# GATv2 plus mean-aggregation GNN kernel: order of the drain waits and the all-engine barrier after the first edge loop

A Trainium2 kernel in raw Bass, reviewed for correctness before it was run.

## The reference

~~~python
import numpy as np
import jax
import jax.numpy as jnp
def _softmax(x, axis=-1):
    return jax.nn.softmax(x, axis=axis)
def _gelu(x):
    return jax.nn.gelu(x, approximate=True)
def _silu(x):
    return jax.nn.silu(x)
def _sigmoid(x):
    return jax.nn.sigmoid(x)
def _layernorm(x, axis=-1, eps=1e-05):
    m = jnp.mean(x, axis=axis, keepdims=True)
    v = jnp.var(x, axis=axis, keepdims=True)
    return (x - m) / jnp.sqrt(v + eps)
def _scatter_add(tgt, idx, src, axis=0):
    return tgt.at[idx].add(src)
def _segment_sum(src, seg, n):
    return jax.ops.segment_sum(src, seg, n)
kernel_name = 'mk_gnn_preln_d2_gnn_r8_747c07'
def setup_inputs(seed: int=0):
    np.random.seed(seed)
    _w = jnp.asarray
    def _rec_inputs():
        import jax
        import jax.numpy as jnp
        _gk = jax.random.key(seed)
        x = -0.0005121 + 1.001 * jax.random.normal(jax.random.fold_in(_gk, 1), (12500, 64), jnp.float32)
        src = jax.random.randint(jax.random.fold_in(_gk, 2), (200000,), 0, 12500, jnp.int32)
        dst = jax.random.randint(jax.random.fold_in(_gk, 3), (200000,), 0, 12500, jnp.int32)
        _o = jnp.argsort(dst, stable=True)
        src = src[_o]
        dst = dst[_o]
        edge_attr_64 = 0.000102155 + 1.00015 * jax.random.normal(jax.random.fold_in(_gk, 11), (200000, 64), jnp.float32)
        return (x, src, dst, edge_attr_64)
    x, src, dst, edge_attr_64 = _rec_inputs()
    def _L0_gnn_setup():
        import jax, jax.numpy as jnp
        import numpy as np
        N, E, F, H, ED = (6250, 62500, 64, 4, 64)
        NEG_SLOPE = 0.2
        BN_EPS = 1e-05
        SM_EPS = 1e-16
        def gatv2_layer(x, edge_index, edge_attr, W_l, b_l, W_r, b_r, W_e, att, bias, gamma, beta):
            n = x.shape[0]
            x_l = (x @ W_l + b_l).reshape(n, H, F)
            x_r = (x @ W_r + b_r).reshape(n, H, F)
            src0, dst0 = (edge_index[0], edge_index[1])
            cnt = jax.ops.segment_sum(jnp.ones((edge_attr.shape[0],), x.dtype), dst0, num_segments=n)
            loop_attr = jax.ops.segment_sum(edge_attr, dst0, num_segments=n) / jnp.maximum(cnt, 1.0)[:, None]
            src = jnp.concatenate([src0, jnp.arange(n, dtype=src0.dtype)])
            dst = jnp.concatenate([dst0, jnp.arange(n, dtype=dst0.dtype)])
            ea = jnp.concatenate([edge_attr, loop_attr], axis=0)
            e_emb = (ea @ W_e).reshape(-1, H, F)
            m = jax.nn.leaky_relu(x_l[src] + x_r[dst] + e_emb, NEG_SLOPE)
            alpha = jnp.einsum('ehf,hf->eh', m, att)
            amax = jax.ops.segment_max(alpha, dst, num_segments=n)
            ex = jnp.exp(alpha - amax[dst])
            denom = jax.ops.segment_sum(ex, dst, num_segments=n)
            alpha = ex / (denom[dst] + SM_EPS)
            out = jax.ops.segment_sum(x_l[src] * alpha[..., None], dst, num_segments=n)
            out = out.mean(axis=1) + bias
            mu = out.mean(axis=0)
            var = out.var(axis=0)
            out = gamma * (out - mu) * jax.lax.rsqrt(var + BN_EPS) + beta
            return jax.nn.relu(out)
        key = jax.random.key(seed)
        ks = jax.random.split(key, 12)
        s = 1.0 / np.sqrt(F)
        se = 1.0 / np.sqrt(ED)
        return {'x': jax.random.normal(ks[0], (N, F), jnp.float32), 'edge_index': jax.random.randint(ks[1], (2, E), 0, N, jnp.int32), 'edge_attr': jax.random.normal(ks[2], (E, ED), jnp.float32), 'W_l': jax.random.normal(ks[3], (F, H * F), jnp.float32) * s, 'b_l': jnp.zeros((H * F,), jnp.float32), 'W_r': jax.random.normal(ks[4], (F, H * F), jnp.float32) * s, 'b_r': jnp.zeros((H * F,), jnp.float32), 'W_e': jax.random.normal(ks[5], (ED, H * F), jnp.float32) * se, 'att': jax.random.normal(ks[6], (H, F), jnp.float32) * s, 'bias': jnp.zeros((F,), jnp.float32), 'gamma': jnp.ones((F,), jnp.float32), 'beta': jnp.zeros((F,), jnp.float32)}
    _L0_gnn_all = _L0_gnn_setup()
    _L0_gnn_in = {k: v for k, v in _L0_gnn_all.items() if k in ('W_l', 'b_l', 'W_r', 'b_r', 'W_e', 'att', 'bias', 'gamma', 'beta')}
    del _L0_gnn_all
    def _L1_gnn_setup():
        import jax, jax.numpy as jnp
        import numpy as np
        N_NODES = 12500
        N_EDGES = 150000
        DIM_IN = 64
        DIM_OUT = 64
        key = jax.random.key(seed)
        k_x, k_e, k_wl, k_wr = jax.random.split(key, 4)
        x = jax.random.normal(k_x, (N_NODES, DIM_IN), dtype=jnp.float32)
        edge_index = jax.random.randint(k_e, (2, N_EDGES), 0, N_NODES, dtype=jnp.int64)
        scale = 1.0 / np.sqrt(DIM_IN)
        w_l = jax.random.uniform(k_wl, (DIM_OUT, DIM_IN), dtype=jnp.float32, minval=-scale, maxval=scale)
        w_r = jax.random.uniform(k_wr, (DIM_OUT, DIM_IN), dtype=jnp.float32, minval=-scale, maxval=scale)
        b = jnp.zeros((DIM_OUT,), dtype=jnp.float32)
        return {'x': x, 'edge_index': edge_index, 'w_l': w_l, 'w_r': w_r, 'b': b}
    _L1_gnn_all = _L1_gnn_setup()
    _L1_gnn_in = {k: v for k, v in _L1_gnn_all.items() if k in ('w_l', 'w_r', 'b')}
    del _L1_gnn_all
    return {'x': x, 'src': src, 'dst': dst, 'edge_attr_64': edge_attr_64, 'L0_gnn_W_l': _L0_gnn_in['W_l'], 'L0_gnn_b_l': _L0_gnn_in['b_l'], 'L0_gnn_W_r': _L0_gnn_in['W_r'], 'L0_gnn_b_r': _L0_gnn_in['b_r'], 'L0_gnn_W_e': _L0_gnn_in['W_e'], 'L0_gnn_att': _L0_gnn_in['att'], 'L0_gnn_bias': _L0_gnn_in['bias'], 'L0_gnn_gamma': _L0_gnn_in['gamma'], 'L0_gnn_beta': _L0_gnn_in['beta'], 'L1_gnn_w_l': _L1_gnn_in['w_l'], 'L1_gnn_w_r': _L1_gnn_in['w_r'], 'L1_gnn_b': _L1_gnn_in['b']}
def reference(x, src, dst, edge_attr_64, L0_gnn_W_l, L0_gnn_b_l, L0_gnn_W_r, L0_gnn_b_r, L0_gnn_W_e, L0_gnn_att, L0_gnn_bias, L0_gnn_gamma, L0_gnn_beta, L1_gnn_w_l, L1_gnn_w_r, L1_gnn_b):
    import jax
    import jax.numpy as jnp
    def _L0_gnn_ref(x, edge_index, edge_attr, W_l, b_l, W_r, b_r, W_e, att, bias, gamma, beta):
        import jax, jax.numpy as jnp
        import numpy as np
        N, E, F, H, ED = (6250, 62500, 64, 4, 64)
        NEG_SLOPE = 0.2
        BN_EPS = 1e-05
        SM_EPS = 1e-16
        def gatv2_layer(x, edge_index, edge_attr, W_l, b_l, W_r, b_r, W_e, att, bias, gamma, beta):
            n = x.shape[0]
            x_l = (x @ W_l + b_l).reshape(n, H, F)
            x_r = (x @ W_r + b_r).reshape(n, H, F)
            src0, dst0 = (edge_index[0], edge_index[1])
            cnt = jax.ops.segment_sum(jnp.ones((edge_attr.shape[0],), x.dtype), dst0, num_segments=n)
            loop_attr = jax.ops.segment_sum(edge_attr, dst0, num_segments=n) / jnp.maximum(cnt, 1.0)[:, None]
            src = jnp.concatenate([src0, jnp.arange(n, dtype=src0.dtype)])
            dst = jnp.concatenate([dst0, jnp.arange(n, dtype=dst0.dtype)])
            ea = jnp.concatenate([edge_attr, loop_attr], axis=0)
            e_emb = (ea @ W_e).reshape(-1, H, F)
            m = jax.nn.leaky_relu(x_l[src] + x_r[dst] + e_emb, NEG_SLOPE)
            alpha = jnp.einsum('ehf,hf->eh', m, att)
            amax = jax.ops.segment_max(alpha, dst, num_segments=n)
            ex = jnp.exp(alpha - amax[dst])
            denom = jax.ops.segment_sum(ex, dst, num_segments=n)
            alpha = ex / (denom[dst] + SM_EPS)
            out = jax.ops.segment_sum(x_l[src] * alpha[..., None], dst, num_segments=n)
            out = out.mean(axis=1) + bias
            mu = out.mean(axis=0)
            var = out.var(axis=0)
            out = gamma * (out - mu) * jax.lax.rsqrt(var + BN_EPS) + beta
            return jax.nn.relu(out)
        return gatv2_layer(x, edge_index, edge_attr, W_l, b_l, W_r, b_r, W_e, att, bias, gamma, beta)
    def _L1_gnn_ref(x, edge_index, w_l, w_r, b):
        import jax, jax.numpy as jnp
        import numpy as np
        N_NODES = 12500
        N_EDGES = 150000
        DIM_IN = 64
        DIM_OUT = 64
        src = edge_index[0]
        dst = edge_index[1]
        n = x.shape[0]
        msgs = x[src]
        summed = jax.ops.segment_sum(msgs, dst, num_segments=n)
        deg = jax.ops.segment_sum(jnp.ones((msgs.shape[0],), dtype=x.dtype), dst, num_segments=n)
        mean_aggr = summed / jnp.maximum(deg, 1.0)[:, None]
        out = mean_aggr @ w_l.T + x @ w_r.T + b
        return out
    edge_index = jnp.stack([src, dst])
    h = jnp.maximum(_layernorm(x, axis=-1), 0.0)
    x = x + _L0_gnn_ref(h, edge_index, edge_attr_64, L0_gnn_W_l, L0_gnn_b_l, L0_gnn_W_r, L0_gnn_b_r, L0_gnn_W_e, L0_gnn_att, L0_gnn_bias, L0_gnn_gamma, L0_gnn_beta)
    h = jnp.maximum(_layernorm(x, axis=-1), 0.0)
    x = x + _L1_gnn_ref(h, edge_index, L1_gnn_w_l, L1_gnn_w_r, L1_gnn_b)
    return x
_drawn_inputs = setup_inputs
def setup_inputs(seed=0):
    import zlib
    import numpy as np
    out = dict(_drawn_inputs(seed))
    spreads = {'L0_gnn_b_l': (0.0, 0.463),
     'L0_gnn_b_r': (0.0, 0.458),
     'L0_gnn_bias': (0.0, 0.8),
     'L0_gnn_gamma': (1.0, 0.2),
     'L0_gnn_beta': (0.0, 0.1),
     'L1_gnn_b': (0.0, 0.1)}
    factors = {}
    for name, (base, spread) in spreads.items():
        noise = np.random.default_rng([zlib.crc32(name.encode()), seed]).standard_normal(out[name].shape)
        drawn = base * np.exp(spread * noise) if base else spread * noise
        out[name] = jnp.asarray(drawn.astype(out[name].dtype))
    for name, factor in factors.items():
        out[name] = (out[name] * factor).astype(out[name].dtype)
    return out
~~~

## The kernel before

This version failed with a semaphore race:

~~~text
SemaphoreRace: SP (I-3059) waits for semaphore $138 st1 >= 16 but is not ordered after Pool (I-1726) (decremented it to 0), which can make it false again: on hardware the wait may pass before that, after it, or never.
~~~

~~~python
import numpy as np
N, E, F, H = 12500, 200000, 64, 4
NB = 98
NP = NB * 128
NT = 1563
NS = 1664
G = 32
NIT = NS // G
NHALF = NS // 16
WC = 66
MC = H * WC
AC = 265
CH = NS * 128 // 32
BIGNEG = -1.0e30
def build(nc, x, src_t, dst_t, dfirst, ea, w_l, b_l, w_r, b_r, w_e, rep, bias, v_l, v_r, cst, trow, out):
    import concourse.bass as bass
    from concourse import mybir
    f32, i32 = mybir.dt.float32, mybir.dt.int32
    ALU, ACT, AX = mybir.AluOpType, mybir.ActivationFunctionType, mybir.AxisListType
    ds = bass.ds
    V, A, P, Q, S = nc.vector, nc.scalar, nc.tensor, nc.gpsimd, nc.sync
    def sb(name, shape, dt=f32):
        return nc.alloc_sbuf_tensor(name, shape, dt).ap()
    def dram(name, shape, dt=f32):
        return nc.dram_tensor(name, shape, dt, kind="Internal").ap()
    BIG = sb("BIG", [128, 98 * AC + 16])
    AL = sb("AL", [128, NS * 4])
    LM = sb("LM", [128, NS * 4])
    X0, SCR = BIG[:, 12000:12000 + NB * F], BIG[:, 18300:18300 + NB * F]
    X = AL[:, 0:NB * F]
    C = sb("C", [128, 128 + 128 + 13 + 1])
    ident, iota, sidx, padm = C[:, 0:128], C[:, 128:256], C[:, 256:269], C[:, 269:270]
    Wz = sb("Wz", [128, MC])
    Wzs = sb("Wzs", [128, MC])
    Wr = sb("Wr", [65, MC])
    Wb = sb("Wb", [1, 2, MC])
    a8 = sb("a8", [128, MC])
    REP = sb("REP", [128, 256 + 192])
    W2 = sb("W2", [128, F])
    Wl2 = sb("Wl2", [128, 2, F])
    Wb5 = sb("Wb5", [5, F])
    ones = sb("ones", [1, 128])
    allone = sb("allone", [128, 128])
    zall = sb("zall", [128, 16, 2, F])
    zo = sb("zo", [128, 2, 256])
    tmp = sb("tmp", [128, 2, MC])
    oh = sb("oh", [128, 3, 128])
    mS = sb("mS", [128, 2, 16], i32)
    mR = sb("mR", [128, 2, 16])
    bT = sb("bT", [1, NS], i32)
    eT = sb("eT", [1, NS], i32)
    sm = sb("sm", [128, 16, NB])
    rb = sb("rb", [128, 8, AC])
    exst = sb("exst", [128, 2, 64])
    PS = nc.alloc_psum_tensor("PS", [128, 8, 512], f32).ap()
    hD = dram("hD", [NP, F])
    h2D = dram("h2D", [NP, F])
    keyD = dram("keyD", [1, NS * 128 + 2])
    metaS = dram("metaS", [NHALF, 128, 16], i32)
    metaR = dram("metaR", [NHALF, 128, 16])
    tabD = dram("tabD", [2, NS], i32)
    hsD = dram("hsD", [NS // 4, 128, 4 * F])
    eaD = dram("eaD", [128, NB * F])
    class Tick:
        def __init__(self, name):
            self.s, self.n = nc.alloc_semaphore(name), 0
        def on(self, ins, k=1):
            ins.then_inc(self.s, k)
            self.n += k
            return ins
        def wait(self, *engines):
            for e in engines:
                e.wait_ge(self.s, self.n)
    def take(eng, sem, k=1):
        eng.wait_ge(sem, k).then_inc(sem, -k)
    sv, sa, sp, sg = Tick("sv"), Tick("sa"), Tick("sp"), Tick("sg")
    nsem = [0]
    def dsem():
        nsem[0] += 1
        return Tick(f"d{nsem[0]}")
    def dma(eng, o, i, t):
        t.on(eng.dma_start(o, i), 16)
    def v(ins):
        sv.on(ins)
        sv.wait(V)
    def barrier():
        nc.all_engine_barrier()
    def bc(ap, shape):
        return ap.to_broadcast(shape)
    dW, dC, dX, dT = dsem(), dsem(), dsem(), dsem()
    X03, X3 = (t.rearrange("p (b f) -> p b f", f=F) for t in (X0, X))
    dma(S, X03, x.rearrange("(b p) f -> p b f", p=128), dX)
    dma(A, C, cst, dC)
    dma(A, bT[0:1, 0:NT], dfirst, dT)
    TR = LM[0:1, 0:NT]
    dma(A, TR, trow, dT)
    def by_head(t, rows):
        return t[rows, :].rearrange("p (h c) -> p h c", c=WC)
    Wz4, Wr4 = by_head(Wz, slice(0, 128)), by_head(Wr, slice(0, 65))
    a84 = by_head(a8, slice(0, 128))
    Wb4 = Wb.rearrange("p t (h c) -> p t h c", c=WC)
    dma(S, REP, rep, dW)
    dma(S, Wz4[0:64, :, 0:F], w_l.rearrange("k (h f) -> k h f", f=F), dW)
    dma(S, Wz4[64:128, :, 0:F], w_e.rearrange("k (h f) -> k h f", f=F), dW)
    dma(S, Wr4[0:64, :, 0:F], w_r.rearrange("k (h f) -> k h f", f=F), dW)
    dma(S, Wb4[:, 0, :, 0:F], b_l.rearrange("(o h f) -> o h f", o=1, f=F), dW)
    dma(S, Wb4[:, 1, :, 0:F], b_r.rearrange("(o h f) -> o h f", o=1, f=F), dW)
    dma(S, W2[0:64, :], v_l, dW)
    dma(S, W2[64:128, :], v_r, dW)
    for h in range(H):
        dma(S, Wl2[(h % 2) * 64:(h % 2) * 64 + 64, h // 2, :], w_l[:, h * F:(h + 1) * F], dW)
    dma(S, Wb5[0:4, :], b_l.rearrange("(h f) -> h f", f=F), dW)
    dma(S, Wb5[4:5, :], bias.rearrange("(o f) -> o f", o=1), dW)
    sg.on(Q.memset(ones, 1.0))
    sg.on(Q.memset(allone, 1.0))
    sg.on(Q.memset(rb[:, :, 264:265], 1.0))
    sg.on(Q.memset(a84[:, :, 64:65], 1.0))
    sg.on(Q.memset(a84[:, :, 65:66], -1.0))
    pad = zall[0:1, 0, 0, 0:1]
    sg.on(Q.memset(pad, -5.0))
    dK = dsem()
    sg.wait(S)
    dma(S, keyD[:, 0:1], pad, dK)
    dma(S, keyD[:, NS * 128 + 1:NS * 128 + 2], pad, dK)
    TB, CMP = BIG[:, 0:2048], BIG[:, 2048:2048 + NT]
    dT.wait(V)
    dC.wait(V, P)
    prow, fbi = LM[0:1, 1600:1600 + NT], eT[0:1, 0:NT]
    v(V.tensor_scalar(fbi, bT[0:1, 0:NT], 7, None, ALU.arith_shift_right))
    v(V.tensor_copy(prow, fbi))
    v(V.tensor_tensor(prow, prow, TR, ALU.add))
    v(V.memset(prow[:, 0:1], 0.0))
    sv.wait(P)
    sg.wait(P)
    for c in range(4):
        w = min(512, NT - 512 * c)
        sp.on(P.matmul(PS[:, c, 0:w], ones, prow[:, 512 * c:512 * c + w], start=True, stop=True))
    sp.wait(A)
    for c in range(4):
        w = min(512, NT - 512 * c)
        sa.on(A.copy(TB[:, 512 * c:512 * c + w], PS[:, c, 0:w]))
    sa.wait(V)
    cnt, bst, b128, eoff, bcl = (sm[:, i, 0:13] for i in range(5))
    for k in range(13):
        v(V.tensor_scalar(CMP, TB[:, 0:NT], sidx[:, k:k + 1], None, ALU.is_le))
        v(V.tensor_reduce(cnt[:, k:k + 1], CMP, AX.X, ALU.add))
    v(V.tensor_scalar(cnt, cnt, -1.0, None, ALU.add))
    v(V.tensor_tensor(bst, sidx, cnt, ALU.subtract))
    v(V.tensor_scalar(b128, bst, 128.0, None, ALU.mult))
    v(V.tensor_scalar(bcl, bst, float(NB - 1), None, ALU.min))
    v(V.tensor_scalar(eoff, cnt, 128.0, float(E - 128), ALU.mult, ALU.min))
    tI = sb("tI", [128, 3, 13], i32)
    v(V.tensor_copy(tI[:, 0, :], cnt))
    v(V.tensor_copy(tI[:, 1, :], bcl))
    v(V.tensor_copy(tI[:, 2, :], eoff))
    sv.wait(Q, S)
    dG, dB = dsem(), dsem()
    dI = AL[:, 0:NS].bitcast(i32).rearrange("p (k e) -> p k e", e=128)
    sI = AL[:, NS:2 * NS].bitcast(i32).rearrange("p (k e) -> p k e", e=128)
    for k in range(13):
        for o, t in ((dI, dst_t), (sI, src_t)):
            dG.on(Q.indirect_dma_start(o[:, k, :], None, t,
                                       bass.IndirectOffsetOnAxis(tI[:, 0, k:k + 1], 0)), 16)
    with nc.allow_non_contiguous_dma(reason="two small tables, once"):
        for r in range(2):
            dma(S, tabD[r, :].rearrange("(k p) -> p k", p=128), tI[:, 1 + r, :], dB)
    dB.wait(S)
    dma(S, bT, tabD[0:1, :], dB)
    dma(S, eT, tabD[1:2, :], dB)
    dB.wait(S, V, P)
    dG.wait(V)
    REL = BIG[:, 0:NS].rearrange("p (k e) -> p k e", e=128)
    SF = BIG[:, NS:2 * NS]
    DF = BIG[:, 2 * NS:3 * NS].rearrange("p (k e) -> p k e", e=128)
    V1, V2 = BIG[:, 3 * NS:4 * NS], BIG[:, 4 * NS:5 * NS]
    v(V.tensor_copy(SF, AL[:, NS:2 * NS].bitcast(i32)))
    v(V.tensor_copy(BIG[:, 2 * NS:3 * NS], AL[:, 0:NS].bitcast(i32)))
    for k in range(13):
        sv.on(V.tensor_scalar(REL[:, k, :], DF[:, k, :], b128[:, k:k + 1], None, ALU.subtract))
    sv.wait(V, P)
    RELf, DFf = BIG[:, 0:NS], BIG[:, 2 * NS:3 * NS]
    v(V.tensor_scalar(V1, RELf, 0.0, None, ALU.is_ge))
    v(V.scalar_tensor_tensor(V2, RELf, 127.0, V1, ALU.is_le, ALU.mult))
    v(V.scalar_tensor_tensor(V1, DFf, 1.0, V2, ALU.add, ALU.mult))
    v(V.tensor_scalar(V2, V1, -1.0, None, ALU.add))
    sv.wait(S)
    dma(S, keyD[:, 1:1 + NS * 128].rearrange("o (k p e) -> (o p) k e", p=128, e=128),
        V2.rearrange("p (k e) -> p k e", e=128), dK)
    MR, MS = BIG[:, 5 * NS:6 * NS], BIG[:, 6 * NS:7 * NS].bitcast(i32)
    for which, frm, to in ((0, RELf, MR), (1, SF, MS)):
        for k in range(13):
            bk = which * 4 + k // 4
            sp.on(P.transpose(PS[:, bk, (k % 4) * 128:(k % 4) * 128 + 128], frm[:, k * 128:k * 128 + 128], ident))
        sp.wait(V)
        for q in range(4):
            w = min(512, NS - 512 * q)
            sv.on(V.tensor_copy(to[:, 512 * q:512 * q + w], PS[:, which * 4 + q, 0:w]))
    sv.wait(S)
    dM = dsem()
    dma(S, metaR.rearrange("a p c -> p a c"), MR.rearrange("p (a c) -> p a c", c=16), dM)
    dma(S, metaS.rearrange("a p c -> p a c"), MS.rearrange("p (a c) -> p a c", c=16), dM)
    dM.wait(S)
    dK.wait(S)
    dW.wait(V, P)
    sg.wait(V)
    lin = sm[:, 5, 0:4]
    prod = tmp[:, 0, 0:256].rearrange("p (h f) -> p h f", f=F)
    attv = REP[:, 0:256].rearrange("p (h f) -> p h f", f=F)
    def extend(w4, n):
        v(V.tensor_tensor(prod[0:n], w4[:, :, 0:F], attv[0:n], ALU.mult))
        v(V.tensor_reduce(lin[0:n], prod[0:n], AX.X, ALU.add))
        v(V.tensor_scalar(w4[:, :, 64], lin[0:n], 0.2, None, ALU.mult))
        v(V.tensor_scalar(w4[:, :, 65], lin[0:n], -0.2, None, ALU.mult))
    v(V.tensor_scalar(a84[:, :, 0:F], attv, 0.8, None, ALU.mult))
    v(V.tensor_tensor(Wb4[:, 0, :, 0:F], Wb4[:, 0, :, 0:F], Wb4[:, 1, :, 0:F], ALU.add))
    extend(Wz4, 128)
    extend(Wr4[0:64], 64)
    extend(Wb4[:, 0, :, :], 1)
    v(V.tensor_copy(Wr[64:65, :], Wb[:, 0, :]))
    v(V.tensor_copy(Wzs, Wz))
    v(V.tensor_tensor(Wzs[0:64, :], Wzs[0:64, :], Wr[0:64, :], ALU.add))
    v(V.tensor_scalar(Wl2, Wl2, 0.25, None, ALU.mult))
    v(V.tensor_scalar(Wb5[0:4, :], Wb5[0:4, :], 0.25, None, ALU.mult))
    def layernorm_relu(xin, hout, scr, t0):
        s3 = scr.rearrange("p (b f) -> p b f", f=F)
        mean, var, rstd = sm[:, t0, :], sm[:, t0 + 1, :], sm[:, t0 + 2, :]
        v(V.tensor_reduce(mean, xin, AX.X, ALU.add))
        v(V.tensor_scalar(mean, mean, 1.0 / F, None, ALU.mult))
        v(V.tensor_tensor(hout, xin, bc(mean.unsqueeze(2), [128, NB, F]), ALU.subtract))
        sv.wait(A)
        sa.on(A.activation(s3, hout, ACT.Square))
        sa.wait(V)
        v(V.tensor_reduce(var, s3, AX.X, ALU.add))
        v(V.tensor_scalar(var, var, 1.0 / F, 1e-5, ALU.mult, ALU.add))
        sv.wait(A)
        sa.on(A.activation(var, var, ACT.Sqrt))
        sa.wait(V)
        v(V.reciprocal(rstd, var))
        v(V.tensor_scalar(hout, hout, 0.0, None, ALU.max))
        v(V.tensor_tensor(hout, hout, bc(rstd.unsqueeze(2), [128, NB, F]), ALU.mult))
    dX.wait(V)
    H0 = AL[:, 0:NB * F]
    H03 = H0.rearrange("p (b f) -> p b f", f=F)
    layernorm_relu(X03, H03, SCR, 8)
    sv.wait(S, P)
    dH = dsem()
    dma(S, hD.rearrange("(b p) f -> p b f", p=128), H03, dH)
    barrier()
    hT = zo.rearrange("p t c -> p (t c)")[0:65, :].rearrange("p (t c) -> p t c", c=128)
    sv.on(V.memset(hT[64:65, :, :], 1.0))
    sv.wait(P)
    xr_t, xr_c, xr_m, xr_o = [], [], [], []
    for b in range(NB):
        if b >= 2:
            P.wait_ge(sa.s, xr_c[b - 2])
        sp.on(P.transpose(PS[0:64, b % 2, 0:128], H03[:, b, :], ident))
        xr_t.append(sp.n)
        A.wait_ge(sp.s, sp.n)
        if b >= 4:
            A.wait_ge(sp.s, xr_m[b - 4])
        sa.on(A.copy(hT[0:64, b % 4, :], PS[0:64, b % 2, 0:128]))
        xr_c.append(sa.n)
        P.wait_ge(sa.s, sa.n)
        if b >= 2:
            P.wait_ge(sv.s, xr_o[b - 2])
        sp.on(P.matmul(PS[:, 2 + b % 2, 0:MC], hT[:, b % 4, :], Wr, start=True, stop=True))
        xr_m.append(sp.n)
        V.wait_ge(sp.s, sp.n)
        sv.on(V.tensor_copy(BIG[:, b * MC:(b + 1) * MC], PS[:, 2 + b % 2, 0:MC]))
        xr_o.append(sv.n)
    v(V.memset(LM, 0.0))
    dH.wait(S, Q)
    barrier()
    def sems(name, n):
        return [nc.alloc_semaphore(f"{name}{i}") for i in range(n)]
    hs, es, st, ms, mr, mf = sems("hs", 8), sems("es", 16), sems("st", 4), sems("ms", 2), sems("mr", 2), sems("mf", 2)
    ef, t_rdy, zo_rdy, oh_rdy, ea_rdy, m_rdy, dv_done, c_stt, c_acc, go = sems("p1_", 10)
    assert [q.num for q in hs] == list(range(hs[0].num, hs[0].num + 8))
    Q.inc_swdge_sem(hs, [64] * 8, mode="add")
    for q in st:
        S.sem_inc(q, 16)
    for q in mf:
        S.sem_inc(q, 1)
    S.sem_inc(ef, 16)
    S.sem_inc(dv_done, 2)
    S.sem_inc(c_acc, 1)
    barrier()
    def load_meta(i, half, src=True):
        take(S, mf[half])
        row = ds(i * 2 + half, 1)
        S.dma_start(mR[:, half, :], metaR[row, :, :].rearrange("a p c -> (a p) c")).then_inc(mr[half], 16)
        if src:
            S.dma_start(mS[:, half, :], metaS[row, :, :].rearrange("a p c -> (a p) c")).then_inc(ms[half], 16)
    def table(eng, tab, i, name, top):
        regs = [eng.alloc_register(f"{name}{j}") for j in range(G)]
        for q in range(0, G, 16):
            eng.load(regs[q:q + 16], tab[0:1, ds(i * G + q, 16)])
        return regs, top
    def value(eng, t, j):
        return eng.snap(t[0][j], donate=True, min_val=0, max_val=t[1])
    def onehot(j, sem):
        half = j // 16
        if j % 16 == 0:
            take(V, mr[half], 16)
        V.tensor_scalar(oh[:, j % 3, :], iota, mR[:, half, j % 16:j % 16 + 1], None, ALU.is_equal).then_inc(sem, 1)
    LM3 = LM
    with nc.Fori(0, NIT) as i:
        et = table(S, eT, i, "e", E - 128)
        for j in range(G):
            if j in (0, 8):
                load_meta(i, j // 8)
            take(S, ef)
            S.dma_start(zall[:, j % 16, 1, :], ea[ds(value(S, et, j), 128), :]).then_inc(es[j % 16], 16)
        for j in range(G):
            if j % 16 == 0:
                Q.inc_swdge_sem(hs[j // 4:j // 4 + 4], [64] * 4, mode="sub")
                Q.sem_inc(go, 1)
                take(Q, ms[j // 16], 16)
            if j % 4 == 0:
                take(Q, st[(j % 16) // 4], 16)
            Q.indirect_dma_start(zall[:, j % 16, 0, :], None, hD,
                                 bass.IndirectOffsetOnAxis(mS[:, j // 16, j % 16:j % 16 + 1], 0)
                                 ).then_inc(hs[j // 4], 16)
        pt = table(P, bT, i, "pb", NB - 1)
        def turn(j):
            if j % 16 == 0:
                take(P, go)
            if j % 4 == 0:
                P.wait_ge(hs[j // 4], 64)
            take(P, es[j % 16], 16)
            ins = P.transpose(PS[:, j % 2, 0:128], zall[:, j % 16, :, :].rearrange("p t f -> p (t f)"), ident)
            take(P, oh_rdy)
            P.transpose(PS[:, j % 2, 128:256], oh[:, j % 3, :], ident).then_inc(t_rdy, 1)
        def products(j):
            take(P, dv_done)
            P.matmul(PS[:, 4 + j % 2, 0:F], oh[:, j % 3, :], zall[:, j % 16, 1, :],
                     start=True, stop=True).then_inc(ea_rdy, 1)
            take(P, zo_rdy)
            k = P.matmul(PS[:, 2 + j % 2, 0:MC], zo[:, j % 2, 0:128], Wz, start=True, stop=False)
            k.then_inc(ef, 1)
            P.matmul(PS[:, 2 + j % 2, 0:MC], zo[:, j % 2, 128:256], BIG[:, ds(value(P, pt, j) * MC, MC)],
                     start=False, stop=True).then_inc(m_rdy, 1)
            if j % 16 == 15:
                P.sem_inc(mf[j // 16], 1)
        turn(0)
        for j in range(G):
            if j + 1 < G:
                turn(j + 1)
            products(j)
        for j in range(G):
            take(A, t_rdy)
            A.copy(zo[:, j % 2, :], PS[:, j % 2, 0:256]).then_inc(zo_rdy, 1)
            if j % 4 == 3:
                q = (j % 16) // 4
                A.dma_start(hsD[ds(i * (G // 4) + j // 4, 1), :, :].rearrange("a p (s f) -> (a p) s f", f=F),
                            zall[:, 4 * q:4 * q + 4, 0, :]).then_inc(st[q], 16)
        vt = table(V, bT, i, "vb", NB - 1)
        for j in range(3):
            onehot(j, oh_rdy)
        for j in range(G):
            take(V, ea_rdy)
            take(V, c_acc)
            a = LM3[:, ds(value(V, vt, j) * F, F)]
            V.tensor_tensor(a, a, PS[:, 4 + j % 2, 0:F], ALU.add).then_inc(c_acc, 1)
            take(V, m_rdy)
            V.scalar_tensor_tensor(tmp[:, j % 2, :], PS[:, 2 + j % 2, 0:MC], 0.0, a8,
                                   ALU.max, ALU.mult).then_inc(c_stt, 1)
            if j + 3 < G:
                onehot(j + 3, oh_rdy)
            take(V, c_stt)
            V.tensor_reduce(AL[:, ds(i * (4 * G) + 4 * j, 4)],
                            tmp[:, j % 2, :].rearrange("p (h c) -> p h c", c=WC), AX.X, ALU.add).then_inc(dv_done, 1)
    for q in st:
        S.wait_ge(q, 16)
    barrier()
    dE = dsem()
    dma(S, eaD, LM[:, 0:NB * F], dE)
    D, Fl, AT = BIG[:, 0:CH + 2], BIG[:, 6660:6660 + CH + 1], BIG[:, 13320:13320 + CH]
    dD = dsem()
    kf = keyD[0, :]
    for h in range(4):
        rows = bass.AP(kf.tensor, 0, [[CH, 32], [1, CH + 2]])
        dma(S, D[h:128:4, :], rows, dD)
    AL4 = AL.rearrange("p (j c h) -> p c j h", c=52, h=4)
    dE.wait(V)
    v(V.tensor_copy(LM.rearrange("p (c j h) -> p c j h", j=32, h=4), AL4))
    sv.wait(P)
    def move(q, o, i):
        if q % 2:
            sa.on(A.copy(o, i))
        else:
            sv.on(V.tensor_copy(o, i))
    marks = []
    for q in range(13):
        if q >= 4:
            sv_n, sa_n = marks[q - 4]
            P.wait_ge(sv.s, sv_n)
            P.wait_ge(sa.s, sa_n)
        for r in range(4):
            sp.on(P.transpose(PS[:, q % 4, r * 128:r * 128 + 128], LM[:, (4 * q + r) * 128:(4 * q + r) * 128 + 128], ident))
        sp.wait(A if q % 2 else V)
        move(q, AT[:, q * 512:q * 512 + 512], PS[:, q % 4, :])
        marks.append((sv.n, sa.n))
    dD.wait(V)
    v(V.tensor_tensor(Fl, D[:, 1:CH + 2], D[:, 0:CH + 1], ALU.not_equal))
    v(V.tensor_scalar(Fl, Fl, BIGNEG, None, ALU.mult))
    sa.wait(V)
    B = D[:, 0:CH]
    ini = sm[:, 0, 0:1]
    row = zall.rearrange("p s a f -> p (s a f)")
    eR, fR, cR = row[0:1, 0:128], row[0:1, 128:256], row[0:1, 256:384]
    def segmented_max(data, flags, backwards):
        def d(ap):
            return ap[:, ::-1] if backwards else ap
        last = B[:, 0:1] if backwards else B[:, CH - 1:CH]
        keep = sm[:, 1, 0:2]
        v(V.tensor_copy(keep[:, 1:2], flags[:, 0:1]))
        v(V.tensor_reduce(keep[:, 1:2], flags, AX.X, ALU.min))
        v(V.tensor_tensor_scan(d(B), d(flags), d(data), BIGNEG, ALU.add, ALU.max))
        v(V.tensor_copy(keep[:, 0:1], last))
        sv.wait(P)
        for c in range(2):
            sp.on(P.matmul(PS[0:1, 4, c * 128:c * 128 + 128], keep[:, c:c + 1], ident, start=True, stop=True))
        sp.wait(V)
        v(V.tensor_copy(row[0:1, 0:256], PS[0:1, 4, 0:256]))
        v(V.memset(cR, BIGNEG))
        e3, f3, c3 = (t.rearrange("p (j h) -> p h j", h=4) for t in (eR, fR, cR))
        for h in range(4):
            if backwards:
                o, a, b = c3[:, h, 0:31][:, ::-1], f3[:, h, 1:32][:, ::-1], e3[:, h, 1:32][:, ::-1]
            else:
                o, a, b = c3[:, h, 1:32], f3[:, h, 0:31], e3[:, h, 0:31]
            v(V.tensor_tensor_scan(o, a, b, BIGNEG, ALU.add, ALU.max))
        sv.wait(P)
        sp.on(P.matmul(PS[:, 5, 0:1], cR, ones[0:1, 0:1], start=True, stop=True))
        sp.wait(V)
        v(V.tensor_copy(ini, PS[:, 5, 0:1]))
        v(V.tensor_tensor_scan(d(B), d(flags), d(data), ini, ALU.add, ALU.max))
    segmented_max(AT, Fl[:, 0:CH], False)
    FW = BIG[:, 19980:19980 + 5990]
    dE.wait(V, A)
    FWD = LM
    v(V.tensor_copy(FWD, B))
    segmented_max(FWD, Fl[:, 1:CH + 1], True)
    v(V.tensor_tensor(AT, AT, B, ALU.subtract))
    sv.wait(A)
    sa.on(A.activation(AT, AT, ACT.Exp))
    v(V.scalar_tensor_tensor(FWD, Fl[:, 1:CH + 1], 0.0, B, ALU.is_lt, ALU.mult))
    sa.wait(P)
    sv.wait(P)
    v(V.tensor_copy(B, FWD))
    sv.wait(P)
    marks = []
    LM4 = LM.rearrange("p (j c h) -> p c j h", c=52, h=4)
    for q in range(26):
        frm, to = (AT, AL4) if q < 13 else (B, LM4)
        k = q % 13
        if q >= 4:
            sv_n, sa_n = marks[q - 4]
            P.wait_ge(sv.s, sv_n)
            P.wait_ge(sa.s, sa_n)
        for r in range(4):
            c = 4 * k + r
            sp.on(P.transpose(PS[:, q % 4, r * 128:r * 128 + 128], frm[:, c * 128:c * 128 + 128], ident))
        sp.wait(A if q % 2 else V)
        move(q, to[:, 4 * k:4 * k + 4, :, :], PS[:, q % 4, :].rearrange("p (c j h) -> p c j h", c=4, h=4))
        marks.append((sv.n, sa.n))
    barrier()
    v(V.memset(BIG[:, 0:NB * AC], 0.0))
    hb = zall.rearrange("p s a f -> p (s a f)").rearrange("p (q s f) -> p q s f", s=4, f=F)
    hqa, hqd = sems("hqa", 4), sems("hqd", 4)
    o2_rdy, x_rdy, ag_rdy, rbf, hbf, c2_acc, x_st = sems("p2_", 7)
    S.sem_inc(hbf, 4)
    S.sem_inc(rbf, 8)
    S.sem_inc(c2_acc, 1)
    barrier()
    with nc.Fori(0, NIT) as i:
        for j in range(0, G, 4):
            if j in (0, 8):
                load_meta(i, j // 8, False)
            take(S, hbf)
            q = (j // 4) % 4
            r = hsD[ds(i * (G // 4) + j // 4, 1), :, :].rearrange("a p c -> (a p) c")
            S.dma_start(hb[:, q, 0:3, :].rearrange("p s f -> p (s f)"), r[:, 0:3 * F]).then_inc(hqa[q], 16)
            S.dma_start(hb[:, q, 3, :], r[:, 3 * F:4 * F]).then_inc(hqd[q], 16)
        for j in range(G):
            q = (j // 4) % 4
            if j % 16 == 0:
                A.copy(exst[:, j // 16, :], AL[:, ds(i * (4 * G) + 4 * j, 64)]).then_inc(x_st, 1)
                take(A, x_st)
            if j % 4 == 0:
                take(A, rbf, 4)
                if j >= 8:
                    A.sem_inc(hbf, 1)
                r0 = j % 8
                A.copy(rb[:, r0:r0 + 4, 256:260],
                       AL[:, ds(i * (4 * G) + 4 * j, 16)].rearrange("p (s h) -> p s h", h=4))
                A.copy(rb[:, r0:r0 + 4, 260:264],
                       LM[:, ds(i * (4 * G) + 4 * j, 16)].rearrange("p (s h) -> p s h", h=4))
                take(A, hqa[q], 16)
            if j % 4 != 3:
                for h in range(H):
                    k = A.activation(rb[:, j % 8, h * F:(h + 1) * F], hb[:, q, j % 4, :], ACT.Copy,
                                     scale=exst[:, j // 16, (j % 16) * 4 + h:(j % 16) * 4 + h + 1])
                k.then_inc(x_rdy, 1)
        A.sem_inc(hbf, 0 + 0) if False else None
        for j in range(G):
            take(P, o2_rdy)
            if j % 4 != 3:
                take(P, x_rdy)
            P.matmul(PS[:, j % 3, 0:AC], oh[:, j % 3, :], rb[:, j % 8, :], start=True, stop=True).then_inc(ag_rdy, 1)
        vt = table(V, bT, i, "wb", NB - 1)
        def own(j):
            q = (j // 4) % 4
            take(V, hqd[q], 16)
            V.tensor_tensor(rb[:, j % 8, 0:256].rearrange("p (h f) -> p h f", f=F),
                            bc(hb[:, q, 3, :].unsqueeze(1), [128, 4, F]),
                            bc(AL[:, ds(i * (4 * G) + 4 * j, 4)].unsqueeze(2), [128, 4, F]), ALU.mult)
        for j in range(3):
            onehot(j, o2_rdy)
        own(3)
        for j in range(G):
            take(V, ag_rdy)
            take(V, c2_acc)
            a = BIG[:, ds(value(V, vt, j) * AC, AC)]
            V.tensor_tensor(a, a, PS[:, j % 3, 0:AC], ALU.add).then_inc(c2_acc, 1)
            if j % 4 == 3:
                V.sem_inc(rbf, 4)
            if j % 16 == 15:
                V.sem_inc(mf[j // 16], 1)
            if j % 4 == 1 and j + 6 < G and j > 0:
                own(j + 6) if False else None
            if j % 4 == 0 and j + 7 < G:
                own(j + 7)
            if j + 3 < G:
                onehot(j + 3, o2_rdy)
        S.sem_inc(hbf, 0) if False else None
        A.sem_inc(hbf, 2)
    barrier()
    dS = dsem()
    dma(S, LM[:, 0:NB * F], eaD, dS)
    ACC = BIG[:, 0:NB * AC].rearrange("p (b c) -> p b c", c=AC)
    es3 = LM[:, 0:NB * F].rearrange("p (b f) -> p b f", f=F)
    den, Mx, ct = ACC[:, :, 256:260], ACC[:, :, 260:264], ACC[:, :, 264]
    SM = sm
    rc, ac1 = SM[:, 0, :], SM[:, 1, :]
    def sm4(k):
        return SM[:, k:k + 4, :].rearrange("p k b -> p (k b)").rearrange("p (b h) -> p b h", h=4)
    as4, w4 = sm4(2), sm4(6)
    v(V.tensor_scalar(rc, ct, 1.0, None, ALU.max))
    v(V.reciprocal(rc, rc))
    v(V.tensor_scalar(ac1, ct, 1.0, -1.0, ALU.min, ALU.add))
    v(V.tensor_scalar(ac1, ac1, -BIGNEG, None, ALU.mult))
    v(V.tensor_tensor(Mx, Mx, bc(ac1.unsqueeze(2), [128, NB, 4]), ALU.add))
    GB = 7
    zg = AL[:, 0:2 * GB * 128].rearrange("p (t g c) -> p t g c", t=2, c=128)
    hDv = hD.rearrange("(b p) f -> p b f", p=128)
    dZ = [dsem(), dsem()]
    dS.wait(V)
    seen = {}
    grp_done = []
    for g in range(NB // GB):
        t = g % 2
        if g >= 2:
            S.wait_ge(sp.s, grp_done[g - 2])
            V.wait_ge(sp.s, grp_done[g - 2])
        dma(S, zg[:, t, :, 0:F], hDv[:, g * GB:(g + 1) * GB, :], dZ[t])
        sv.on(V.tensor_tensor(zg[:, t, :, F:128], es3[:, g * GB:(g + 1) * GB, :],
                              bc(rc[:, g * GB:(g + 1) * GB].unsqueeze(2), [128, GB, F]), ALU.mult))
        sv.wait(P)
        dZ[t].wait(P)
        for u in range(GB):
            b = g * GB + u
            if b >= 2:
                P.wait_ge(sa.s, seen["c", b - 2])
            sp.on(P.transpose(PS[:, b % 2, 0:128], zg[:, t, u, :], ident))
            sp.wait(A)
            if b >= 2:
                A.wait_ge(sp.s, seen["m", b - 2])
            sa.on(A.copy(zo[:, b % 2, 0:128], PS[:, b % 2, 0:128]))
            seen["c", b] = sa.n
            sa.wait(P)
            if b >= 2:
                P.wait_ge(sv.s, seen["r", b - 2])
            P.matmul(PS[:, 2 + b % 2, 0:MC], zo[:, b % 2, 0:128], Wzs, start=True, stop=False)
            sp.on(P.matmul(PS[:, 2 + b % 2, 0:MC], ones, Wb[:, 0, :], start=False, stop=True))
            seen["m", b] = sp.n
            sp.wait(V)
            v(V.scalar_tensor_tensor(tmp[:, b % 2, :], PS[:, 2 + b % 2, 0:MC], 0.0, a8, ALU.max, ALU.mult))
            sv.on(V.tensor_reduce(as4[:, b, :], tmp[:, b % 2, :].rearrange("p (h c) -> p h c", c=WC),
                                  AX.X, ALU.add))
            seen["r", b] = sv.n
        grp_done.append(sp.n)
    sv.wait(V)
    v(V.tensor_tensor(w4, Mx, as4, ALU.max))
    v(V.tensor_tensor(Mx, Mx, w4, ALU.subtract))
    v(V.tensor_tensor(as4, as4, w4, ALU.subtract))
    sv.wait(A)
    sa.on(A.activation(Mx, Mx, ACT.Exp))
    sa.on(A.activation(as4, as4, ACT.Exp))
    sa.wait(V)
    v(V.tensor_tensor(den, den, Mx, ALU.mult))
    v(V.tensor_tensor(den, den, as4, ALU.add))
    v(V.tensor_scalar(w4, den, 1e-16, None, ALU.add))
    v(V.reciprocal(w4, w4))
    v(V.tensor_tensor(Mx, Mx, w4, ALU.mult))
    v(V.tensor_tensor(as4, as4, w4, ALU.mult))
    v(V.tensor_tensor(den, den, w4, ALU.mult))
    v(V.memset(ACC[:, :, 260], 1.0)) if False else None
    ow = sm4(10)
    v(V.tensor_copy(ow, Mx))
    v(V.memset(ACC[:, :, 260:261], 1.0))
    Y = AL[:, 2 * GB * 128:2 * GB * 128 + 0]
    Y = LM[:, 0:NB * F]
    Y3 = Y.rearrange("p (b f) -> p b f", f=F)
    hw = rb.rearrange("p s c -> p (s c)")[:, 0:1792].rearrange("p (g h f) -> p g h f", h=4, f=F)
    aT = zo
    a5 = tmp[0:5, :, 0:128]
    seen = {}
    grp_done = []
    for g in range(NB // GB):
        t = g % 2
        bs = slice(g * GB, (g + 1) * GB)
        if g >= 2:
            S.wait_ge(sv.s, grp_done[g - 2])
        else:
            sv.wait(S)
        dma(S, zg[:, t, :, 0:F], hDv[:, bs, :], dZ[t])
        dZ[t].wait(V)
        acc4 = ACC[:, bs, 0:256].rearrange("p b (h f) -> p b h f", f=F)
        full = [128, GB, 4, F]
        for u in range(GB):
            b = g * GB + u
            sv.on(V.tensor_tensor(acc4[:, u], acc4[:, u], bc(ow[:, b, :].unsqueeze(2), [128, 4, F]), ALU.mult))
            sv.on(V.tensor_tensor(hw[:, u], bc(zg[:, t, u, 0:F].unsqueeze(1), [128, 4, F]),
                                  bc(as4[:, b, :].unsqueeze(2), [128, 4, F]), ALU.mult))
        sv.wait(V)
        sv.on(V.tensor_tensor(ACC[:, bs, 0:256], ACC[:, bs, 0:256], hw.rearrange("p g h f -> p g (h f)"), ALU.add))
        grp_done.append(sv.n)
        sv.wait(P)
        for u in range(GB):
            b = g * GB + u
            k = b % 2
            if b >= 2:
                P.wait_ge(sa.s, seen["c", b - 2])
            P.transpose(PS[:, k, 0:128], ACC[:, b, 0:128], ident)
            P.transpose(PS[:, k, 128:256], ACC[:, b, 128:256], ident)
            sp.on(P.transpose(PS[0:5, k, 256:384], ACC[:, b, 256:261], ident))
            sp.wait(A)
            if b >= 2:
                A.wait_ge(sp.s, seen["m", b - 2])
            sa.on(A.copy(aT[:, k, :], PS[:, k, 0:256]))
            sa.on(A.copy(a5[:, k, :], PS[0:5, k, 256:384]))
            seen["c", b] = sa.n
            sa.wait(P)
            if b >= 2:
                P.wait_ge(sv.s if False else sa.s, seen["y", b - 2])
            P.matmul(PS[:, 2 + k, 0:F], aT[:, k, 0:128], Wl2[:, 0, :], start=True, stop=False)
            P.matmul(PS[:, 2 + k, 0:F], aT[:, k, 128:256], Wl2[:, 1, :], start=False, stop=False)
            sp.on(P.matmul(PS[:, 2 + k, 0:F], a5[:, k, :], Wb5, start=False, stop=True))
            seen["m", b] = sp.n
            sp.wait(A)
            sa.on(A.copy(Y3[:, b, :], PS[:, 2 + k, 0:F]))
            seen["y", b] = sa.n
    sa.wait(V)
    barrier()
    dma(S, X3, x.rearrange("(b p) f -> p b f", p=128), dX)
    YC, SQ = BIG[:, 0:NB * F], BIG[:, NB * F:2 * NB * F]
    YC3, SQ3 = (t.rearrange("p (b f) -> p b f", f=F) for t in (YC, SQ))
    gam, bet, b1 = REP[:, 256:320], REP[:, 320:384], REP[:, 384:448]
    part, mu, sc = rb[:, 0, 0:F], rb[:, 1, 0:F], rb[:, 2, 0:F]
    def total(t3, to, scale):
        v(V.tensor_reduce(part, t3.rearrange("p b f -> p f b"), AX.X, ALU.add))
        sv.wait(P)
        sp.on(P.matmul(PS[:, 0, 0:F], allone, part, start=True, stop=True))
        sp.wait(V)
        v(V.tensor_scalar(to, PS[:, 0, 0:F], scale, None, ALU.mult))
    def whole(ap):
        return bc(ap.unsqueeze(1), [128, NB, F])
    v(V.tensor_scalar(Y3[:, NB - 1, :], Y3[:, NB - 1, :], padm, None, ALU.mult))
    total(Y3, mu, 1.0 / N)
    v(V.tensor_tensor(YC3, Y3, whole(mu), ALU.subtract))
    v(V.tensor_scalar(YC3[:, NB - 1, :], YC3[:, NB - 1, :], padm, None, ALU.mult))
    sv.wait(A)
    sa.on(A.activation(SQ, YC, ACT.Square))
    sa.wait(V)
    total(SQ3, sc, 1.0 / N)
    v(V.tensor_scalar(sc, sc, 1e-5, None, ALU.add))
    sv.wait(A)
    sa.on(A.activation(sc, sc, ACT.Sqrt))
    sa.wait(V)
    v(V.reciprocal(sc, sc))
    v(V.tensor_tensor(sc, sc, gam, ALU.mult))
    v(V.tensor_tensor(YC3, YC3, whole(sc), ALU.mult))
    v(V.tensor_tensor(YC3, YC3, whole(bet), ALU.add))
    v(V.tensor_scalar(YC, YC, 0.0, None, ALU.max))
    dX.wait(V)
    v(V.tensor_tensor(X, X, YC, ALU.add))
    Z2 = BIG[:, 2 * NB * F:4 * NB * F].rearrange("p (b c) -> p b c", c=128)
    layernorm_relu(X3, YC3, SQ, 8)
    dH2 = dsem()
    sv.wait(S)
    dma(S, h2D.rearrange("(b p) f -> p b f", p=128), YC3, dH2)
    v(V.memset(Z2[:, :, 0:F], 0.0))
    v(V.tensor_copy(Z2[:, :, F:128], YC3))
    dH2.wait(S, Q)
    g1 = sems("g1", 8)
    assert [q.num for q in g1] == list(range(g1[0].num, g1[0].num + 8))
    Q.inc_swdge_sem(g1, [64] * 8, mode="add")
    gf, o3_rdy, a3_rdy, c3_acc, go3 = sems("p3_", 5)
    S.sem_inc(gf, 16)
    S.sem_inc(c3_acc, 1)
    barrier()
    Zf = BIG[:, 2 * NB * F:4 * NB * F]
    with nc.Fori(0, NIT) as i:
        load_meta(i, 0)
        load_meta(i, 1)
        for j in range(G):
            if j % 16 == 0:
                Q.inc_swdge_sem(g1[j // 4:j // 4 + 4], [64] * 4, mode="sub")
                Q.sem_inc(go3, 1)
                take(Q, ms[j // 16], 16)
            if j % 4 == 0:
                take(Q, gf, 4)
            Q.indirect_dma_start(zall[:, j % 16, 0, :], None, h2D,
                                 bass.IndirectOffsetOnAxis(mS[:, j // 16, j % 16:j % 16 + 1], 0)
                                 ).then_inc(g1[j // 4], 16)
        for j in range(G):
            take(P, o3_rdy)
            if j % 16 == 0:
                take(P, go3)
            if j % 4 == 0:
                P.wait_ge(g1[j // 4], 64)
            P.matmul(PS[:, j % 3, 0:F], oh[:, j % 3, :], zall[:, j % 16, 0, :],
                     start=True, stop=True).then_inc(a3_rdy, 1)
        vt = table(V, bT, i, "ub", NB - 1)
        for j in range(3):
            onehot(j, o3_rdy)
        for j in range(G):
            take(V, a3_rdy)
            take(V, c3_acc)
            a = Zf[:, ds(value(V, vt, j) * 128, F)]
            V.tensor_tensor(a, a, PS[:, j % 3, 0:F], ALU.add).then_inc(c3_acc, 1)
            if j % 4 == 3:
                V.sem_inc(gf, 4)
            if j % 16 == 15:
                V.sem_inc(mf[j // 16], 1)
            if j + 3 < G:
                onehot(j + 3, o3_rdy)
    barrier()
    v(V.tensor_tensor(Z2[:, :, 0:F], Z2[:, :, 0:F], bc(rc.unsqueeze(2), [128, NB, F]), ALU.mult))
    v(V.tensor_tensor(X3, X3, whole(b1), ALU.add))
    sv.wait(P)
    seen = {}
    dO = dsem()
    outv = out.rearrange("(b p) f -> p b f", p=128)
    for b in range(NB):
        k = b % 2
        if b >= 2:
            P.wait_ge(sa.s, seen["c", b - 2])
        sp.on(P.transpose(PS[:, k, 0:128], Z2[:, b, :], ident))
        sp.wait(A)
        if b >= 2:
            A.wait_ge(sp.s, seen["m", b - 2])
        sa.on(A.copy(zo[:, k, 0:128], PS[:, k, 0:128]))
        seen["c", b] = sa.n
        sa.wait(P)
        if b >= 2:
            P.wait_ge(sv.s, seen["y", b - 2])
        sp.on(P.matmul(PS[:, 2 + k, 0:F], zo[:, k, 0:128], W2, start=True, stop=True))
        seen["m", b] = sp.n
        sp.wait(V)
        sv.on(V.tensor_tensor(X3[:, b, :], X3[:, b, :], PS[:, 2 + k, 0:F], ALU.add))
        seen["y", b] = sv.n
        if b % 14 == 13:
            sv.wait(S)
            dma(S, outv[:, b - 13:b + 1, :], X3[:, b - 13:b + 1, :], dO)
    dO.wait(S)
def kernel(**inputs):
    import concourse.bacc as bacc
    from concourse import mybir
    from concourse.bass_utils import run_bass_kernel_spmd
    a = {k: np.asarray(t) for k, t in inputs.items()}
    src, dst = a["src"], a["dst"]
    cut = E - 64
    arrays = {
        "x": np.concatenate([a["x"], np.zeros((NP - N, F), np.float32)]),
        "src_t": np.concatenate([src[:cut], np.zeros(64, np.int32), src[cut:]]).reshape(NT, 128),
        "dst_t": np.concatenate([dst[:cut], np.full(64, -(1 << 20), np.int32), dst[cut:]]).reshape(NT, 128),
        "dfirst": np.ascontiguousarray(dst[::128]).reshape(1, NT),
        "ea": a["edge_attr_64"],
        "w_l": a["L0_gnn_W_l"], "b_l": a["L0_gnn_b_l"], "w_r": a["L0_gnn_W_r"], "b_r": a["L0_gnn_b_r"],
        "w_e": a["L0_gnn_W_e"],
        "rep": np.tile(np.concatenate([a["L0_gnn_att"].reshape(-1), a["L0_gnn_gamma"], a["L0_gnn_beta"],
                                       a["L1_gnn_b"]])[None, :], (128, 1)),
        "bias": a["L0_gnn_bias"],
        "v_l": np.ascontiguousarray(a["L1_gnn_w_l"].T), "v_r": np.ascontiguousarray(a["L1_gnn_w_r"].T),
    }
    p = np.arange(128)
    arrays["cst"] = np.concatenate([np.eye(128), np.tile(p[None, :], (128, 1)), p[:, None] + 128 * np.arange(13)[None, :],
                                    (p < N - (NB - 1) * 128)[:, None]], axis=1).astype(np.float32)
    arrays["trow"] = np.arange(NT, dtype=np.float32).reshape(1, NT)
    arrays = {k: np.ascontiguousarray(t) for k, t in arrays.items()}
    nc = bacc.Bacc("TRN2", target_bir_lowering=False, num_devices=1)
    aps = [nc.dram_tensor(k, t.shape, mybir.dt.from_np(t.dtype), kind="ExternalInput").ap() for k, t in arrays.items()]
    out = nc.dram_tensor("out", (NP, F), mybir.dt.float32, kind="ExternalOutput").ap()
    build(nc, *aps, out)
    r = run_bass_kernel_spmd(nc, [arrays], core_ids=[0])
    return r.results[0]["out"][:N]
~~~

## The change

The kernel runs both GNN layers over destination-sorted edges, split into 1664 tiles of 128 edges. Three hardware loops compute the attention logits, the weighted aggregation and the mean aggregation, with hand-written credit semaphores between engines. The edit puts the all-engine barrier after the first loop ahead of SP's waits on the four `st` semaphores. Pool's last decrements of `st` then come before those waits, and SP still confirms that the final `hsD` stores have landed.

~~~diff
--- before.py
+++ after.py
@@ -369,11 +369,11 @@
                 onehot(j + 3, oh_rdy)
             take(V, c_stt)
             V.tensor_reduce(AL[:, ds(i * (4 * G) + 4 * j, 4)],
                             tmp[:, j % 2, :].rearrange("p (h c) -> p h c", c=WC), AX.X, ALU.add).then_inc(dv_done, 1)
+    barrier()
     for q in st:
         S.wait_ge(q, 16)
-    barrier()
     dE = dsem()
     dma(S, eaD, LM[:, 0:NB * F], dE)
     D, Fl, AT = BIG[:, 0:CH + 2], BIG[:, 6660:6660 + CH + 1], BIG[:, 13320:13320 + CH]
     dD = dsem()
~~~

## The check

The check is the build for the chip, then a run in the instruction-level simulator with its race detector on. The run must end, and the outputs must be finite and agree with the reference within bounds. The ways it can end:

A. it passes
B. a data race: two accesses to the same memory (SBUF, PSUM or DRAM) that nothing orders, a PSUM bank conflict among them
C. a semaphore race: a wait that different increments can meet, or an increment or clear that is not ordered with a wait and can change what the wait sees
D. deadlock or hang: instructions wait on each other for ever, whether the build finds the cycle, the simulator stops, or the run times out
E. NaN or inf turns up in an output or on the way
F. wrong values: finite, but they differ from the reference by more than the check allows
G. a read of memory that was never written or still holds another tile's data, or an access out of bounds
H. the build refuses the kernel: no space, an operand or instruction that the hardware rules do not allow, or a check of the builder such as low-precision accumulation
I. the chip stops the program with an error

## The review, before the run

**The edit.**
- `st[q]` starts at 16. Each trip Pool takes 16 twice and ACT's store adds 16 twice, so it ends at 16. After `barrier()` every Pool decrement precedes `S.wait_ge(q, 16)`, and only the last store can satisfy it. The reported race is closed.
- The barrier no longer carries store completion to the other engines. VectorE later writes `row`, which is `zall` slots 0 to 2 on partition 0, and those stores read `zall`. SP issues the `dE` DMA after its `st` waits, and `dE.wait(V)` precedes all VectorE work there, so the order holds.
- SP itself reads `hsD` and refills `hb`, so those accesses are ordered too.

**Segmented max.**
- `D`, `Fl` and `AT` occupy disjoint `BIG` ranges. The last `keyD` row ends at 31·6656+6658 = 212994, the exact size.
- PSUM banks `q % 4` are guarded by `marks`. VectorE takes even q and ACT odd q, so the banks are disjoint.
- LM and AL rewrites follow P's reads through `sp`.

**Loop 2 counts per trip.**
- `hbf`: 8 taken; ACT adds 6 at j=8..28 and 2 at the end.
- `rbf`: 32 taken, 32 added. `x_rdy`: 24 each.
- The last two `hbf` credits are given before `own(31)` is known to be done. They serve groups 2 and 3 of the next trip, where SP first takes `mf[1]`, which VectorE raises at j=31. That closes it.
- `own(j)` has no increment of its own. A later `onehot` increment on the same in-order engine covers it.
- `oh` and PSUM slots (j % 3) are reused only after `ag_rdy`. No wait cycle found.

**Loop 3.** `gf` returns 16 credits per half. The `g1` subtraction follows P's earlier waits through `a3_rdy` and `gf`, and `go3` holds P until the subtraction is done.

**After the loops.**
- `zg`, `zo`, `tmp` and `Y` reuse is ordered through `sp`, `sv` and `sa`.
- In the second group pass, from g=2, `hw` is rewritten with no wait behind the previous group's `ACC` add that reads it. This is write-after-read on one in-order engine and should be accepted.
- Several places need the barrier to drain the engines. One is the last `tensor_reduce` into AL, which VectorE then reads through `AL4`.

**Initialisation.** `BIG`, `LM`, `rb` column 264, `Z2` and the key pads are all written before use. Nodes with no edge get −1e30 and `exp` gives 0.

**Numerics: least trusted place.**
- The last edge row is 64 pads followed by 64 real edges, with pads `-(1 << 20)`. Their key becomes −1.
- If edges 199935 and 199936 share a destination, the pads cut that segment in two. With mean degree 16 this is about 94% likely.
- Each half then subtracts its own maximum, and the one-hot sum gives m1+m2 as `Mx`. The halves are weighted e^(a+m2) and e^(a+m1), with the self loop at e^as.
- Only one node is affected directly, but batch norm divides by a small spread. Errors of about 0.3 on tens of its 64 features are plausible.
- Over 800,000 outputs this is about 0.2% in relative norm. A norm-type bound passes it; a strict per-element bound does not.
- Neighbours in layer 2 see it divided by their degree.

The remaining formulas match: the leaky-ReLU split through columns 64 and 65, `Wzs`, head mean 0.25, `den` with `b_l`, `padm` masking, and `rc` for the mean.

Chances: A 0.42, B 0.13, C 0.06, D 0.04, E 0.02, F 0.28, G 0.03, H 0.01, I 0.01.

Forecast: A.

## The result

The version failed with a data race.

~~~text
RaceCondition: Single-core race (core 0)
WRITE(rb) without proper synchronization with prior op READ(rb) which is DVE instruction #10901, but this WRITE is only synchronized with DVE instructions through #10900.
Prior Instruction I-5874 : DVE TensorTensor wait:S[sv]>=500 out=[dt.float32@BIG_set+1855:[[25986, 128], [265, 7], [1, 256]]] in=[dt.float32@BIG_set+1855:[[25986, 128], [265, 7], [1, 256]], dt.float32@rb_set:[[2120, 128], [1, 1792]]] op=AluOpType.add  update:S[sv]++1
Current Instruction I-5985 : DVE TensorTensor out=[dt.float32@rb_set:[[2120, 128], [1, 256]]] in=[dt.float32@AL_set:[[6656, 128], [0, 4], [1, 64]], dt.float32@sm_set+252:[[1568, 128], [1, 4], [0, 64]]] op=AluOpType.mult  update:S[sv]++1
~~~

## The repair

A later version passed the same check. Against the failing version:

~~~diff
--- before.py
+++ after.py
@@ -627,6 +627,7 @@
             sv.wait(S)
         dma(S, zg[:, t, :, 0:F], hDv[:, bs, :], dZ[t])
         dZ[t].wait(V)
+        sv.wait(V)
         acc4 = ACC[:, bs, 0:256].rearrange("p b (h f) -> p b h f", f=F)
         full = [128, GB, 4, F]
         for u in range(GB):
~~~

## Why

**The fault.** In the second group pass, `hw` is a view of the first 1792 columns of `rb`, and every group uses the same columns. For each `u` a multiply writes `hw[:, u]`. The group then ends with `sv.on(V.tensor_tensor(ACC[:, bs, 0:256], ACC[:, bs, 0:256], hw.rearrange("p g h f -> p g (h f)"), ALU.add))`, which reads all of it. From the third group on, VectorE waits for nothing that covers this add before it writes `hw` again.

**Which trip.**
- The prior instruction works on `BIG_set+1855`. Since 1855 = 7 · 265, it covers blocks 7 to 13, so it is the closing add of g=1.
- The current instruction reads `sm_set+252`. `as4` starts at 2 · 98 = 196, and (252 − 196) / 4 = 14. It is therefore the `hw` multiply of block 14, with g=2 and u=0. It reads `AL` from offset 0, which fits t=0.
- It writes `rb` columns 0 to 255, which the add reads.

**Why g=1 was clean and g=2 is not.** At g=0 and g=1 the branch `sv.wait(S)` makes SP wait for all VectorE work so far before it issues the `zg` load. `dZ[t].wait(V)` then passes that order back to VectorE, so group 0's add is covered before group 1 writes `hw`.

At g=2 the branch is `S.wait_ge(sv.s, grp_done[g - 2])`. SP waits only for group 0's add, which is enough for its own reuse of `zg`. The load then tells VectorE nothing about group 1's add.

The newest VectorE work that VectorE has waited for is what `sv.wait(V)` covered just before group 1's add. The message prints that wait as `S[sv]>=500`. The add itself raises `sv` to 501, and before the reported write no wait asks VectorE for 501. Hence the add is #10901 and the write is synchronized only through #10900, the multiply in front of it. TensorE does wait for 501, and ScalarE waits for TensorE, but VectorE waits on neither of them here.

**The repair.** The added `sv.wait(V)` after `dZ[t].wait(V)` waits for the current `sv.n`. At g=2 that is 501, the add's own completion. Only VectorE raises `sv` in this loop, and all those increments come from instructions earlier in its own stream, so the wait cannot block for ever. The write now follows a completed read, which is a real ordering rather than a silenced check. At g=0 and g=1 the wait repeats what the DMA path already gives. It is needed from g=2 to g=13. The later version with this one line passed.

**What has nothing to do with it.** The moved `barrier()` and the `st` waits lie in an earlier phase and touch neither `hw` nor this loop. The earlier version contains the same group-pass lines, but its report was of the `st` wait. This run no longer reports that wait, and the passing version keeps the new order.

**Not settled.** The message reports one pair. That the later transitions, g=2 to g=3 and so on, would be reported too follows from the code but was not run.

## On a chip

No run shows harm on a chip, and it looks unlikely: one other VectorE multiply lies between the two instructions, and the rewritten 256 columns are the ones the add reads first. The Trainium skill's page "VectorE: DVE Perf Modes" measures stale same-engine reads after writes, which one intervening operation removes. It measures no write after a read, so the objection rests on the checker's rule that same-engine order on VectorE needs a completed wait or an explicit drain.

## The review in hindsight

The review found the exact place and trip but chose another letter. It wrote: "In the second group pass, from g=2, `hw` is rewritten with no wait behind the previous group's `ACC` add that reads it." The step that went wrong is the next sentence: "This is write-after-read on one in-order engine and should be accepted." That an in-order queue counts as ordering for the race detector was assumed and not checked.

The code argued against it. The helper `v` follows each VectorE instruction with `sv.wait(V)`, and this same loop has `sv.wait(V)` between the multiplies and the add. In the first loop, the `tmp` slot that `tensor_reduce` reads is rewritten only after a trip through `dv_done`, TensorE and `m_rdy`. That trip also guards the PSUM banks, so these are signs, not proof, that VectorE program order alone is not relied on, for writes after reads included. Asking which wait on VectorE covers `grp_done[1]` before the first `hw` write of g=2 gives none.

The review was right that the edit closed the `st` race. It named the 64 pads as the place of least trust and gave wrong values 0.28. The later version keeps those pads and passed, so they stay within the check's bounds.

## What to carry to other kernels

For hand-written semaphores, treat a scratch buffer that one compute instruction reads and a later compute instruction on the same engine rewrites as a hazard that needs a completion wait or an explicit drain, even when both instructions sit on the same queue. Count the first trips separately: a wait for "everything so far" may cover g=0 and g=1, while a wait for `grp_done[g - 2]` leaves the previous group uncovered. A double-buffer wait protects the buffer with two slots, not a single-slot buffer used beside it. When an edit clears one reported race, check the later phases as well, because the first report says nothing about them.
